# A change to a kernel

A Trainium2 kernel in Tile. Each change is traced through the code before it is run; then its result is given, and at the end why.

## The inputs

From the reference program:

~~~python
kernel_name = 'mk_adj_preln_d1_adj_64_e09971'
def setup_inputs(seed: int = 0):
    np.random.seed(seed)
    _w = jnp.asarray
    def _rec_inputs():
        import jax
        import jax.numpy as jnp
        _gk = jax.random.key(seed)
        x = -0.001547 + 1.001 * jax.random.normal(jax.random.fold_in(_gk, 1), (16, 1024, 64), jnp.float32)
        _a = jax.random.bernoulli(jax.random.fold_in(_gk, 2), 0.00390625, (16, 1024, 1024))
        _a = jnp.logical_or(_a, jnp.swapaxes(_a, -1, -2))
        _a = jnp.logical_or(_a, jnp.eye(1024, dtype=bool))
        _af = _a.astype(jnp.float32)
        adj = _af
        _nm = jnp.ones((16, 1024), dtype=bool)
        nodemask = _nm
        return x, adj, nodemask
    x, adj, nodemask = _rec_inputs()
    def _L0_gnn_setup():
        import jax, jax.numpy as jnp
        import numpy as np
        B, N, C, H = (8, 512, 64, 128)
        T, K = (10, 2)
        TAUS = (0.25, 0.5, 0.75)
        WTS = (0.25, 0.5, 0.25)
        EPS_GIN = 0.0
        AVG_DEG = 32.0
        key = jax.random.key(seed)
        ks = jax.random.split(key, 6)
        x = jax.random.normal(ks[0], (B, N, C), jnp.float32)
        u = jax.random.uniform(ks[1], (B, N, N))
        a = u < AVG_DEG / N
        adj = jnp.maximum(a, jnp.swapaxes(a, 1, 2)).astype(jnp.float32)
        mask = jax.random.bernoulli(ks[2], 0.9, (B, N))
        W1 = jax.random.normal(ks[3], (C, H), jnp.float32) / np.float32(np.sqrt(C))
        b1 = jnp.zeros((H,), jnp.float32)
        W2 = jax.random.normal(ks[4], (H, C), jnp.float32) / np.float32(np.sqrt(H))
        b2 = jnp.zeros((C,), jnp.float32)
        return {'x': x, 'adj': adj, 'mask': mask, 'W1': W1, 'b1': b1, 'W2': W2, 'b2': b2}
    _L0_gnn_all = _L0_gnn_setup()
    _L0_gnn_in = {k: v for k, v in _L0_gnn_all.items() if k in ('W1', 'b1', 'W2', 'b2', )}
    del _L0_gnn_all
    return {
        "x": x,
        "adj": adj,
        "nodemask": nodemask,
        "L0_gnn_W1": _L0_gnn_in["W1"],
        "L0_gnn_b1": _L0_gnn_in["b1"],
        "L0_gnn_W2": _L0_gnn_in["W2"],
        "L0_gnn_b2": _L0_gnn_in["b2"],
    }
~~~

## The kernel

This version passes the check below. Parts that the changes do not touch are left out, as marked.

~~~python
# ... lines 1 to 4 stand in the diff
from concourse._compat import with_exitstack
F32 = mybir.dt.float32
F16 = mybir.dt.float16
BF16 = mybir.dt.bfloat16
FP8 = mybir.dt.float8e4
FP8W = mybir.dt.float8e5
I32 = mybir.dt.int32
U16 = mybir.dt.uint16
U8 = mybir.dt.uint8
AF = mybir.ActivationFunctionType
OP = mybir.AluOpType
AX = mybir.AxisListType
P = 128
N = 1024
C = 64
H = 128
NT = N // P
HALF = 512
WEIGHTS = (0.25, 0.5, 0.25)
EPS = 1e-5
NG = 16
NB = 32
NSEL = 6
# ... lines 28 to 39 stand in the diff
    tc: tile.TileContext,
    x: bass.AP,
    adj: bass.AP,
    nodemask: bass.AP,
    W1: bass.AP,
    b1: bass.AP,
    W2: bass.AP,
    b2: bass.AP,
    cbf: bass.AP,
    cf32: bass.AP,
    ci32: bass.AP,
    out: bass.AP,
):
    nc = tc.nc
    B = x.shape[0]
    assert B % 2 == 0 and x.shape[1:] == (N, C)
    cst = ctx.enter_context(tc.tile_pool(name="cst", bufs=1))
    wk = ctx.enter_context(tc.tile_pool(name="wk", bufs=2))
    psum = ctx.enter_context(tc.tile_pool(name="psum", bufs=1, space=bass.MemoryType.PSUM))
    dram = ctx.enter_context(tc.tile_pool(name="dram", bufs=2, space=bass.MemoryType.DRAM))
    kb = cst.tile([P, BF_AT], BF16, name="kb")
    nc.sync.dma_start(out=kb, in_=cbf[:, :BF_AT])
    kf = cst.tile([P, F32_AT], F32, name="kf")
    nc.sync.dma_start(out=kf, in_=cf32[:, :F32_AT])
    ki = cst.tile([P, ci32.shape[1]], I32, name="ki")
    nc.sync.dma_start(out=ki, in_=ci32)
    (ident16, diff, same, fld0, fld1, fld2, prefix, magic, ones) = (
        kb[:, n * P:(n + 1) * P] for n in range(9)
    )
    fields = (fld0, fld1, fld2)
    iq = kb[:, 9 * P:10 * P]
    ident32 = kf[:, 0:P]
    pick = kf[:, P:P + 124]
    shift = ki[:, 0:1]
    one_i = ki[:, 1:2]
    iota_i = wk.tile([P, N], I32, name="iota_i", tag="skey", bufs=2)
    nc.gpsimd.iota(iota_i, pattern=[[1, N]], base=0, channel_multiplier=0)
    iota = cst.tile([P, N], F16, name="iota")
    nc.vector.tensor_copy(iota, iota_i)
    w1 = cst.tile([C, H], F32, name="w1")
    nc.sync.dma_start(out=w1, in_=W1)
    w2 = cst.tile([H, C], F32, name="w2")
    nc.sync.dma_start(out=w2, in_=W2)
    b1c = cst.tile([H, 1], F32, name="b1c")
    nc.sync.dma_start(out=b1c, in_=b1[:, None])
    b2r = cst.tile([1, C], F32, name="b2r")
    nc.sync.dma_start(out=b2r, in_=b2[None, :])
    ones_r = cst.tile([1, P], F32, name="ones_r")
    nc.vector.memset(ones_r, 1.0)
    eps = cst.tile([P, 1], F32, name="eps")
    nc.vector.memset(eps, EPS)
    table = []
    for n in range(4):
        t = cst.tile([P, 3, 4, P], BF16, name=f"table{n}")
        nc.vector.memset(t, 0.0)
        table.append(t)
    xs, hT, rankT, sorted_d = {}, {}, {}, {}
    first_b = []
    def at_batch(t, b):
        return t[bass.ds(first_b[0] + b, 1)]
    nd, bucket, word_w, maskc = {}, {}, {}, {}
    def prep_pair(pr):
        xt = wk.tile([P, NT, 2, C], F32, name="xt")
        xs[pr] = xt
        for b in range(2):
            nc.sync.dma_start(out=xt[:, :, b, :], in_=at_batch(x, b).rearrange("o (t p) c -> p (o t) c", p=P))
        yield
        rows = xt.rearrange("p t b c -> p (t b) c")
        mean = wk.tile([P, 2 * NT], F32, name="mean")
        nc.vector.tensor_reduce(mean, rows, AX.X, OP.add)
        nc.vector.tensor_scalar(mean, mean, 1.0 / C, None, OP.mult)
        yield
        h = wk.tile([P, 2 * NT, C], F32, name="h", tag="skey", bufs=2)
        nc.vector.tensor_tensor(h, rows, mean[:, :, None].to_broadcast([P, 2 * NT, C]), OP.subtract)
        yield
        sq = wk.tile([P, 2 * NT, C], F32, name="sq", tag="skey", bufs=2)
# ... lines 116 to 126 left out
        for half in range(2):
            tp = psum.tile([P, 4, P], F32, name="tp", tag="pk", bufs=2)
# ... lines 129 to 148 left out
        key, idx = ht, iota
        for s, pairs in exchanges():
# ... lines 151 to 168 left out
            key, idx = k2, i2
        sd = dram.tile([3, P, N], BF16, name="sd")
        sorted_d[pr] = sd
        rest = key
        for n in range(3):
# ... lines 174 to 176 left out
            if n < 2:
                left = wk.tile([P, N], F32, name="left", tag="skey", bufs=2)
                nc.vector.tensor_tensor(left, rest, term, OP.subtract)
                rest = left
# ... lines 181 to 184 left out
        for s, pairs in exchanges():
# ... lines 186 to 196 left out
        for half in range(2):
            tp = psum.tile([P, 4, P], F32, name="tp", tag="pk", bufs=2)
# ... lines 199 to 203 left out
    def prep_batch(b):
# ... lines 205 to 211 left out
        for t in range(NT):
            at = wk.tile([P, N], F32, name="at")
            nc.sync.dma_start(out=at, in_=at_batch(adj, b).rearrange("o n m -> (o n) m")[t * P:(t + 1) * P, :])
            ne = wk.tile([P, N], BF16, name="ne")
            nc.vector.tensor_scalar(ne, at, 0.0, 0.5, OP.is_gt, OP.mult)
            nc.gpsimd.affine_select(
                out=ne[:, t * P:(t + 1) * P], in_=ne[:, t * P:(t + 1) * P], pattern=[[-1, P]],
                compare_op=OP.not_equal, fill=0.0, base=0, channel_multiplier=1,
# ... lines 220 to 226 left out
            many = wk.tile([P, 1], F32, name="many")
# ... lines 228 to 256 left out
        for n, (lo, bits) in enumerate(FIELDS):
# ... lines 258 to 262 left out
        kept = wk.tile([P, NT, N], FP8, name="kept")
# ... lines 264 to 270 left out
    def main(b, background):
        pr, par = divmod(b, 2)
        kept, bk, ww = nd[b], bucket[b], word_w[b]
# ... lines 274 to 282 left out
        coef = wk.tile([P, 2, NSEL, HALF], BF16, name="coef", bufs=1)
        for half in range(2):
            hs = slice(half * HALF, (half + 1) * HALF)
# ... lines 286 to 290 left out
            for n in range(3):
# ... lines 292 to 294 left out
                lo = wk.tile([P, HALF], I32, name="lo", tag="qi", bufs=2)
# ... lines 296 to 301 left out
        agg = []
        for half in range(2):
# ... lines 304 to 309 left out
        def weights(g):
            cs = slice(4 * g, 4 * g + 4)
            wt = wk.tile([P, NT, 4, P], FP8W, name="wt")
            bkb = bk[:, :, cs, None].to_broadcast([P, NT, 4, NB])
            iqb = iq.rearrange("p (o c q) -> p o c q", o=1, q=NB).to_broadcast([P, NT, 4, NB])
            def dst(n):
                return wt[:, :, n, :].rearrange("p t (c q) -> p t c q", q=NB)
            nc.vector.tensor_tensor(dst(0), bkb, iqb, OP.is_lt, saturate=False)
            eq = wk.tile([P, NT, 4, NB], BF16, name="eq", bufs=1)
            nc.vector.tensor_tensor(eq, bkb, iqb, OP.is_equal)
            for n in range(3):
                wb = ww[:, n, :, cs, None].to_broadcast([P, NT, 4, NB])
                nc.gpsimd.tensor_tensor(dst(n + 1), eq, wb, OP.mult, saturate=False)
            return wt
        def pack(wt, half):
# ... lines 325 to 358 left out
        def locate(g, half, s, sel, bits, hot):
            at = psum.tile([P, HALF], F32, name="place")
            nc.tensor.matmul(at, same, sel[:, 0], start=True, stop=False)
            hi = bits.bitcast(BF16).rearrange("p (n two) -> p n two", two=2)[:, :, 1]
            nc.tensor.matmul(at, prefix, hi, start=False, stop=True)
            cand = psum.tile([P, HALF], F32, name="cand")
# ... lines 365 to 373 left out
        def add(g, half, s, val):
            nc.tensor.matmul(
                agg[half], pick[:, 60 - 4 * g:124 - 4 * g], val, start=False,
# ... lines 377 to 381 left out
        for n in range(len(units) + 3):
            if n >= 3:
                g, half, s = units[n - 3]
                add(g, half, s, st.pop(n - 3))
            if 2 <= n < len(units) + 2:
                g, half, s = units[n - 2]
                st[n - 2] = locate(g, half, s, *st.pop(n - 2))
            if 1 <= n < len(units) + 1:
                pk_n, hot = st.pop(n - 1)
                st[n - 1] = (*words(pk_n, hot), hot)
            if n < len(units):
                g, half, s = units[n]
                if s == 0:
                    if half == 0:
                        wt = weights(g)
                    packed = pack(wt, half)
# ... lines 398 to 400 left out
            next(background, None)
        res = wk.tile([P, NT, C], F32, name="res")
        for half in range(2):
            o = wk.tile([C, HALF], F32, name="o", bufs=1)
            nc.scalar.copy(o, agg[half])
            hp = psum.tile([P, HALF], F32, name="hp", tag="pk", bufs=2)
            nc.tensor.matmul(hp, w1, o, start=True, stop=True)
            h1 = wk.tile([P, HALF], F32, name="h1", bufs=1)
            nc.scalar.activation(h1, hp, AF.Relu, bias=b1c)
            yp = psum.tile([P, 4, C], F32, name="yp", tag="pk", bufs=2)
            for t in range(4):
                n = 4 * half + t
                nc.tensor.matmul(yp[:, t], h1[:, t * P:(t + 1) * P], w2, start=True, stop=False)
                nc.tensor.matmul(yp[:, t], ones_r, b2r, start=False, stop=True)
                nc.vector.scalar_tensor_tensor(
                    res[:, n], yp[:, t], maskc[b][:, n:n + 1], xs[pr][:, n, par, :], OP.mult, OP.add
                )
        nc.sync.dma_start(out=at_batch(out, b).rearrange("o (t p) c -> p (o t) c", p=P), in_=res)
    def drain(gen):
        for _ in gen:
            pass
    with tc.For_i(0, B, 2) as first:
        first_b.append(first)
        drain(prep_pair(0))
        for b in range(2):
            drain(prep_batch(b))
            main(b, iter(()))
@with_exitstack
def list_layer(
    ctx: ExitStack,
    tc: tile.TileContext,
    x: bass.AP,
    adj: bass.AP,
    nodemask: bass.AP,
    W1: bass.AP,
    b1: bass.AP,
    W2: bass.AP,
    b2: bass.AP,
    cbf: bass.AP,
    cf32: bass.AP,
    out: bass.AP,
    flag: bass.AP,
):
    nc = tc.nc
    B = x.shape[0]
    assert x.shape[1:] == (N, C)
    cst = ctx.enter_context(tc.tile_pool(name="cst", bufs=1))
    wk = ctx.enter_context(tc.tile_pool(name="wk", bufs=2))
    psum = ctx.enter_context(tc.tile_pool(name="psum", bufs=1, space=bass.MemoryType.PSUM))
# ... lines 450 to 462 stand in the diff
    w2 = cst.tile([H, C], F32, name="w2")
# ... lines 464 to 472 stand in the diff
    nc.vector.memset(eps, EPS)
    quarter = cst.tile([P, 1], F32, name="quarter")
    nc.vector.memset(quarter, 0.25)
    mask = cst.tile([P, B, NT], F32, name="mask")
    mu = wk.tile([P, B, NT], U8, name="mu", bufs=1)
# ... lines 478 to 484 stand in the diff
        for t in range(NT):
            at = wk.tile([P, N], F32, name="at", bufs=2)
# ... lines 487 to 511 stand in the diff
        nc.vector.tensor_scalar(bias, sk, -1.5, -2047.0, OP.mult, OP.add)
        half = wk.tile([P, NT], F32, name="half")
        nc.vector.tensor_scalar(half, sk, 0.5, 1.0, OP.mult, OP.add)
# ... lines 515 to 525 stand in the diff
            dist = wk.tile([P, N], F16, name="dist")
            for n in range(2):
                rk = psum.tile([P, HALF], F32, name="rk", tag="mx", bufs=4)
                last = 4 * n + 3
                for s in range(last + 1):
                    lo = max(s - 4 * n, 0)
                    if s >= 4 * n:
                        nc.tensor.matmul(
                            rk[:, lo * P:(lo + 1) * P], ne[:, s, ts], upper,
                            start=(s == 0), stop=(s == last), skip_group_check=True,
                        )
                        lo += 1
                    if lo < 4:
                        nc.tensor.matmul(
                            rk[:, lo * P:], ne[:, s, ts], full[:, None, :].to_broadcast([P, 4 - lo, P]),
# ... lines 541 to 551 stand in the diff
            for n in range(2):
                kp = psum.tile([P, 4, P], F32, name="kp", tag="mx", bufs=4)
                nc.tensor.matmul(kp, plus, ne[:, 4 * n:4 * n + 4, ts], start=True, stop=False)
                nc.tensor.matmul(kp, minus, rem[:, 4 * n:4 * n + 4, ts], start=False, stop=False)
                for s in range(4):
# ... lines 557 to 729 stand in the diff
    nc.tensor.matmul(fp, worst, ones_col(cst, nc), start=True, stop=True)
    nc.vector.tensor_scalar(flag, fp, 0.0, None, OP.is_gt)
def ones_col(pool, nc):
# ... lines 733 to 738 stand in the diff
    while p < size:
        k = p
        while k >= 1:
            for j in range(k % p, size - k, 2 * k):
                for i in range(min(k, size - j - k)):
                    if (i + j) // (2 * p) == (i + j + k) // (2 * p) and i + j + k < n:
                        pairs.append((i + j, i + j + k))
            k //= 2
        p *= 2
    live, used = set(outs), []
    for a, b in reversed(pairs):
        if a in live or b in live:
# ... lines 751 to 757 stand in the diff
    tc: tile.TileContext,
    x: bass.AP,
    adj: bass.AP,
    nodemask: bass.AP,
    W1: bass.AP,
    b1: bass.AP,
    W2: bass.AP,
    b2: bass.AP,
    cbf: bass.AP,
    cf32: bass.AP,
    ci32: bass.AP,
    out: bass.AP,
):
    keep = ctx.enter_context(tc.tile_pool(name="keep", bufs=1))
    flag = keep.tile([1, 1], I32, name="flag")
    list_layer(tc, x, adj, nodemask, W1, b1, W2, b2, cbf, cf32, out, flag)
    full = tc.nc.values_load(flag[0:1, 0:1], min_val=0, max_val=1)
    with tc.If(full > 0):
        dense_layer(tc, x, adj, nodemask, W1, b1, W2, b2, cbf, cf32, ci32, out)
def constants():
    import ml_dtypes
    import numpy as np
    k, m = np.arange(P)[:, None], np.arange(P)[None, :]
    block = k // NB == m // NB
    kk, mm = k % NB, m % NB
    mats = [
        k == m,
        1.0 * (k == m) - 1.0 * (block & (kk == mm + 1)),
        block,
        *(block & (mm >= lo) & (mm < lo + bits) for lo, bits in FIELDS),
        block * (0.5 * (kk < mm) + 0.25 * (kk == mm)),
        block * float(1 << 23),
        np.ones((P, P)),
        np.broadcast_to(mm, (P, P)),
    ]
    cbf = np.concatenate([np.asarray(a, np.float32) for a in mats], 1).astype(ml_dtypes.bfloat16)
    pick = np.arange(124)[None, :] - 60 == np.arange(P)[:, None] // NB
    cf32 = np.concatenate([np.eye(P), pick], 1).astype(np.float32)
    pos = np.arange(P) % NB
    inside = sum(np.where((pos >= lo) & (pos < lo + bits), pos - lo, 0) for lo, bits in FIELDS)
# ... lines 798 to 810 stand in the diff
    import concourse.bacc as bacc
    from concourse.bass_utils import run_bass_kernel_spmd
    cbf, cf32, ci32 = constants()
    given = {
        "x": x, "adj": adj, "nodemask": np.asarray(nodemask).view(np.uint8),
        "w1": L0_gnn_W1, "b1": L0_gnn_b1, "w2": L0_gnn_W2, "b2": L0_gnn_b2,
        "cbf": cbf, "cf32": cf32, "ci32": ci32,
    }
    nc = bacc.Bacc("TRN2", target_bir_lowering=False, num_devices=1)
    arrays, args = {}, []
    for name, a in given.items():
        a = np.ascontiguousarray(a)
        arrays[f"in_{name}_dram"] = a
        args.append(nc.dram_tensor(f"in_{name}_dram", a.shape, mybir.dt.from_np(a.dtype), kind="ExternalInput").ap())
    args.append(nc.dram_tensor("out_dram", tuple(x.shape), F32, kind="ExternalOutput").ap())
    with tile.TileContext(nc) as tc:
        quantile_graph_layer(tc, *args)
    r = run_bass_kernel_spmd(nc, [arrays], core_ids=[0])
    return r.results[0]["out_dram"]
~~~

## The check

Each version is built for the chip and then run in the instruction-level simulator with its race detector on. The run must end, and the outputs must be finite and agree with the reference within bounds. A version can fail by a data race, a semaphore race, a deadlock, NaN or inf, wrong values, a read of memory that it has not written, or a refusal by the build. The simulator fills memory that was never written with NaN and refuses most reads of bytes that still belong to an earlier tile. Tile gives a tile its slot at its first write; tiles of one tag take their slots in the order in which the code first writes them, while other ready work may be reordered; a deadlock over slots is found when the kernel is built.

## Change 1, to the kernel above

~~~diff
--- before.py
+++ after.py
@@ -1,4 +1,5 @@
 from contextlib import ExitStack
+from itertools import chain
 import concourse.bass as bass
 import concourse.tile as tile
 from concourse import mybir
@@ -28,12 +29,19 @@
 FIELDS = ((0, 11), (11, 11), (22, 10))
 CAP = 24
 TOP = 19
-SLOTS = CAP + 1
+CAPS = (13, 11, 11, 10, 9, 8, 7, 6)
+CLASSES = (((0,), 13), ((1, 2, 3), 11), ((4, 5), 9), ((6, 7), 7))
+MANY = 10
+FEW = 32
+GROUP = 8
+KEYS = NT * 33
+PASSED = (0, 24, 40, 56, 72, 80, 88, 96, 104)
 BIG = 3.0e38
 BF_AT = 10 * P
-BF_COLS = 8 * P + 32
+BF_COLS = 11 * P + 33
 F32_AT = P + 124
-F32_COLS = P + 4 + TOP
+F32_PARTS = (0, P, P + 4, P + 4 + TOP, P + 28 + TOP, P + 36 + TOP, P + 44 + TOP, P + 44 + TOP + GROUP // 4)
+F32_COLS = F32_PARTS[-1]
 @with_exitstack
 def dense_layer(
     ctx: ExitStack,
@@ -450,13 +458,20 @@
     dram = ctx.enter_context(tc.tile_pool(name="dram", bufs=2, space=bass.MemoryType.DRAM))
     kb = cst.tile([P, BF_COLS], BF16, name="kb")
     nc.sync.dma_start(out=kb, in_=cbf[:, BF_AT:BF_AT + BF_COLS])
-    ident16, ones16, base = kb[:, 0:P], kb[0:1, P:2 * P], kb[0:1, 2 * P:4 * P]
-    kw = cst.tile([P, 4 * P + 32], FP8W, name="kw")
-    nc.vector.tensor_copy(kw, kb[:, 4 * P:8 * P + 32], saturate=False)
+    ident16, ones16, base = kb[:, 0:P], kb[:, P:2 * P], kb[0:1, 2 * P:2 * P + KEYS + 1]
+    minus16, before16 = kb[:, 5 * P:6 * P], kb[:, 6 * P:7 * P]
+    kw = cst.tile([P, 4 * P + 33], FP8W, name="kw")
+    nc.vector.tensor_copy(kw, kb[:, 7 * P:11 * P + 33], saturate=False)
     plus, minus, upper, full, nibble = (*(kw[:, n * P:(n + 1) * P] for n in range(4)), kw[:, 4 * P:])
     kf = cst.tile([P, F32_COLS], F32, name="kf")
     nc.sync.dma_start(out=kf, in_=cf32[:, F32_AT:F32_AT + F32_COLS])
-    ident32, tau4, place = kf[:, 0:P], kf[:, P:P + 4], kf[:, P + 4:P + 4 + TOP]
+    ident32, tau4, place, desc, cap, row, shift = (
+        kf[:, lo:hi] for lo, hi in zip(F32_PARTS, F32_PARTS[1:])
+    )
+    iota_i = wk.tile([P, N], I32, name="iota_i", tag="at", bufs=2)
+    nc.gpsimd.iota(iota_i, pattern=[[1, N]], base=0, channel_multiplier=0)
+    iota = cst.tile([P, N], F16, name="iota")
+    nc.vector.tensor_copy(iota, iota_i)
     w1 = cst.tile([P, H], F32, name="w1")
     for n in range(2):
         nc.sync.dma_start(out=w1[n * C:(n + 1) * C], in_=W1)
@@ -464,9 +479,8 @@
     nc.sync.dma_start(out=w2, in_=W2)
     b1c = cst.tile([H, 1], F32, name="b1c")
     nc.sync.dma_start(out=b1c, in_=b1[:, None])
-    b2r = cst.tile([1, 8, C], F32, name="b2r")
-    for n in range(8):
-        nc.sync.dma_start(out=b2r[:, n], in_=b2[None, :])
+    b2r = cst.tile([1, C], F32, name="b2r")
+    nc.sync.dma_start(out=b2r, in_=b2[None, :])
     ones_r = cst.tile([1, P], F32, name="ones_r")
     nc.vector.memset(ones_r, 1.0)
     eps = cst.tile([P, 1], F32, name="eps")
@@ -478,7 +492,12 @@
     nc.sync.dma_start(out=mu, in_=nodemask.rearrange("b (t p) -> p b t", p=P))
     nc.vector.tensor_copy(mask, mu)
     over = cst.tile([P, 2, B, NT], F32, name="over")
-    neT, nbs, rems, lists, coefs = {}, {}, {}, {}, {}
+    place_of = cst.tile([P, B, NT], I32, name="place_of")
+    neT, nbs, rems, perms = {}, {}, {}, {}
+    pack = cst.tile([P, NT, KEYS + 1], F16, name="pack")
+    nc.vector.tensor_scalar(pack[:, :, KEYS], row, 1.0, None, OP.add)
+    lists, coefs, tables, ys = {}, {}, {}, {}
+    group_idx, group_num, group_tab = {}, {}, {}
     def load(b):
         ne = wk.tile([P, NT, N], FP8, name="ne", bufs=2)
         neT[b] = ne
@@ -487,25 +506,30 @@
             nc.sync.dma_start(out=at, in_=adj[b, t * P:(t + 1) * P, :])
             sg = wk.tile([P, N], BF16, name="sg")
             nc.scalar.activation(sg, at, AF.Sign)
-            nc.gpsimd.affine_select(
-                out=sg[:, t * P:(t + 1) * P], in_=sg[:, t * P:(t + 1) * P], pattern=[[-1, P]],
-                compare_op=OP.not_equal, fill=0.0, base=0, channel_multiplier=1,
-            )
-            tp = psum.tile([P, NT, P], BF16, name="tp")
-            for s in range(NT):
-                nc.tensor.transpose(tp[:, s], sg[:, s * P:(s + 1) * P], ident16)
-            nc.scalar.activation(ne[:, :, t * P:(t + 1) * P], tp, AF.Relu, saturate=False)
-            yield
-        nb = psum.tile([P, 2, NT], F32, name="nb", tag="misc")
+            for n in range(2):
+                tp = psum.tile([P, 4, P], F32, name="tp", tag="mx", bufs=4)
+                for s in range(4):
+                    m = 4 * n + s
+                    nc.tensor.matmul(
+                        tp[:, s], sg[:, m * P:(m + 1) * P], ident16, start=(s == 0), stop=(s == 3 and t // 4 != n),
+                        skip_group_check=True,
+                    )
+                if t // 4 == n:
+                    nc.tensor.matmul(tp[:, t % 4], minus16, ident16, start=False, stop=True, skip_group_check=True)
+                nc.scalar.activation(
+                    ne[:, 4 * n:4 * n + 4, t * P:(t + 1) * P], tp, AF.Relu, saturate=False
+                )
+            yield 0.1
+        nb = psum.tile([P, NT], F32, name="nb", tag="misc")
         for t in range(NT):
             for s in range(NT):
                 nc.tensor.matmul(
-                    nb[:, 0, t:t + 1], ne[:, s, t * P:(t + 1) * P], full[:, 0:1], start=(s == 0), stop=(s == NT - 1)
+                    nb[:, t:t + 1], ne[:, s, t * P:(t + 1) * P], full[:, 0:1], start=(s == 0), stop=(s == NT - 1)
                 )
         sk = wk.tile([P, NT], I32, name="sk")
-        nc.vector.tensor_scalar(sk, nb[:, 0], 1.0, None, OP.add)
+        nc.vector.tensor_scalar(sk, nb, 1.0, None, OP.add)
         many = wk.tile([P, NT], F32, name="many")
-        nc.vector.tensor_scalar(many, nb[:, 0], 10.0, None, OP.is_gt)
+        nc.vector.tensor_scalar(many, nb, 10.0, None, OP.is_gt)
         nc.vector.tensor_scalar(sk, sk, 1, None, OP.logical_shift_right)
         nc.vector.tensor_tensor(many, many, mask[:, b], OP.mult)
         bias = wk.tile([P, NT], F32, name="bias")
@@ -515,11 +539,11 @@
         nc.vector.tensor_tensor(half, half, many, OP.mult)
         nc.vector.tensor_scalar(half, half, 1.0, None, OP.subtract)
         nbs[b] = bias, half
-        yield
+        yield 1.4
     def drop(b):
         ne = neT[b]
         bias, half = nbs.pop(b)
-        rem = wk.tile([P, NT, N], FP8, name="rem")
+        rem = wk.tile([P, NT, N], BF16, name="rem", tag="wide", bufs=1)
         rems[b] = rem
         for t in range(NT):
             ts = slice(t * P, (t + 1) * P)
@@ -541,11 +565,10 @@
                             start=(s == 0 and n == 1), stop=False, skip_group_check=True,
                         )
                 nc.scalar.activation(dist[:, n * HALF:(n + 1) * HALF], rk, AF.Abs, bias=bias[:, t:t + 1])
-            nc.vector.tensor_scalar(rem[:, t], dist, half[:, t:t + 1], None, OP.is_equal, saturate=False)
-            yield
+            nc.vector.tensor_scalar(rem[:, t], dist, half[:, t:t + 1], None, OP.is_equal)
+            yield 0.5
     def keep(b):
         ne, rem = neT.pop(b), rems.pop(b)
-        keys = wk.tile([P, NT, CAP], F32, name="keys")
         for t in range(NT):
             ts = slice(t * P, (t + 1) * P)
             kept = wk.tile([P, NT, P], FP8, name="kept")
@@ -557,173 +580,328 @@
                     at = (4 * n + s) * P
                     nc.tensor.matmul(kp[:, s], rem[:, t, at:at + P], minus, start=False, stop=(s == 3))
                 nc.scalar.activation(kept[:, 4 * n:4 * n + 4], kp, AF.Relu, saturate=False)
-            code = psum.tile([P, 2 * P], F32, name="code")
-            nc.tensor.matmul(code, ones16, base, start=True, stop=False)
+            code = psum.tile([P, NT, 33], F32, name="code", tag="code", bufs=2)
             for s in range(NT):
-                nc.tensor.matmul(code[:, 32 * s:32 * s + 32], kept[:, s], nibble, start=False, stop=(s == NT - 1))
-            rest = wk.tile([P, 2 * P], F32, name="rest", bufs=1)
-            left = code
-            for n in range(3):
-                top = keys[:, t, 8 * n:8 * n + 8]
-                nc.vector.max(top, left)
-                if n < 2:
-                    nc.vector.match_replace(rest, top, left, 0.0)
+                nc.tensor.matmul(
+                    code[:, s], kept[:, s], nibble, start=(s == 0), stop=(s == NT - 1), skip_group_check=True
+                )
+            nc.scalar.copy(pack[:, t, :KEYS], code.rearrange("p s k -> p (s k)"))
+            yield 0.1
+    def order(b):
+        num = wk.tile([P, NT], F32, name="num")
+        nc.vector.tensor_reduce(num, pack[:, :, :KEYS].rearrange("p t (s k) -> p t s k", k=33)[:, :, :, 32], AX.X, OP.add)
+        nc.vector.tensor_scalar(over[:, 0, b], num, float(CAP - 1), None, OP.subtract)
+        nc.vector.tensor_scalar(num, num, float(CAP - 1), None, OP.min)
+        shape = [P, NT, CAP]
+        num_b, desc_b = num[:, :, None].to_broadcast(shape), desc[:, None, :].to_broadcast(shape)
+        same = wk.tile(shape, BF16, name="same")
+        nc.vector.tensor_tensor(same, num_b, desc_b, OP.is_equal)
+        more = wk.tile(shape, BF16, name="more")
+        nc.vector.tensor_tensor(more, num_b, desc_b, OP.is_gt)
+        yield 1.5
+        ps = psum.tile([P, NT + 1, CAP], F32, name="ps", tag="misc")
+        for t in range(NT):
+            nc.tensor.matmul(
+                ps, ones16, more[:, t:t + 1].to_broadcast([P, NT + 1, CAP]), start=(t == 0), stop=False
+            )
+        for t in range(NT - 1):
+            nc.tensor.matmul(
+                ps[:, t + 1:NT], ones16, same[:, t:t + 1].to_broadcast([P, NT - 1 - t, CAP]),
+                start=False, stop=False,
+            )
+        nc.tensor.matmul(ps[:, :NT], before16, same, start=False, stop=True)
+        at = wk.tile(shape, F32, name="at_e", bufs=1)
+        nc.vector.tensor_tensor(at, ps[:, :NT], same, OP.mult)
+        place_f = wk.tile([P, NT], F32, name="place_f")
+        nc.vector.tensor_reduce(place_f, at, AX.X, OP.add)
+        nc.vector.tensor_scalar(place_of[:, b], place_f, float(N - 1), 0.0, OP.min, OP.max)
+        nc.vector.tensor_tensor(
+            at, ps[:, NT:].to_broadcast(shape), row[:, :, None].to_broadcast(shape), OP.is_le
+        )
+        numP = wk.tile([P, NT], F32, name="numP")
+        nc.vector.tensor_reduce(numP, at[:, :, 1:], AX.X, OP.add)
+        nc.vector.tensor_scalar(numP, numP, -1.0, float(CAP - 1), OP.mult, OP.add)
+        nc.vector.tensor_tensor(over[:, 1, b], numP, cap, OP.subtract)
+        yield 2.2
+        perm = wk.tile([P, NT, N], BF16, name="perm", tag="wide", bufs=1)
+        for t in range(NT):
+            nc.vector.tensor_scalar(perm[:, t], iota, place_f[:, t:t + 1], None, OP.is_equal)
+            yield 0.45
+        perms[b] = perm, numP
+    def collect(b):
+        perm, numP = perms.pop(b)
+        keys = wk.tile([P, PASSED[-1]], F32, name="keys")
+        found = wk.tile([P, PASSED[-1] + NT], F32, name="found")
+        for k in range(NT):
+            flat = psum.tile([P, KEYS + 1], F32, name="codeP", tag="code", bufs=2)
+            code = flat[:, :KEYS].rearrange("p (s k) -> p s k", k=33)
+            nc.tensor.matmul(flat, ones16[0:1], base, start=True, stop=False)
+            for t in range(NT):
+                nc.tensor.matmul(flat, perm[:, t, k * P:(k + 1) * P], pack[:, t], start=False, stop=(t == NT - 1))
+            nc.scalar.copy(found[:, PASSED[-1] + k:PASSED[-1] + k + 1], flat[:, KEYS:])
+            left = code[:, :, :32]
+            rest = wk.tile([P, NT, 32], F32, name="rest", bufs=1)
+            lo, hi = PASSED[k], PASSED[k + 1]
+            for at in range(lo, hi, 8):
+                nc.vector.max(keys[:, at:at + 8], left)
+                if at + 8 < hi:
+                    nc.vector.match_replace(rest, keys[:, at:at + 8], left, 0.0)
                     left = rest
-            yield
-        nc.vector.tensor_scalar(over[:, 0, b], keys[:, :, CAP - 1], 256.0, None, OP.is_ge)
-        kI = wk.tile([P, NT, CAP], I32, name="kI")
+            yield 0.45 * (hi - lo) / 4 - 0.45
+        kI = wk.tile([P, PASSED[-1]], I32, name="kI")
         nc.vector.tensor_copy(kI, keys)
-        at = wk.tile([P, NT, CAP], I32, name="at_i")
+        at = wk.tile([P, PASSED[-1]], I32, name="at_i")
         nc.vector.tensor_scalar(at, kI, 255, None, OP.bitwise_and)
         nc.vector.tensor_scalar(at, at, -4, 1021, OP.mult, OP.add)
-        yield
-        cand = wk.tile([P, NT, 4, CAP], F32, name="cand", bufs=1)
+        cand = wk.tile([P, 4, PASSED[-1]], F32, name="cand", bufs=1)
         for e in range(4):
-            bit = wk.tile([P, NT, CAP], I32, name="bit")
+            bit = wk.tile([P, PASSED[-1]], I32, name="bit")
             nc.vector.tensor_scalar(bit, kI, 11 - e, 1, OP.logical_shift_right, OP.bitwise_and)
-            nc.vector.scalar_tensor_tensor(cand[:, :, e], at, float(e), bit, OP.add, OP.mult)
-        yield
-        found = wk.tile([P, NT, CAP], F32, name="found", bufs=1)
-        for t in range(NT):
-            left = cand[:, t].rearrange("p e s -> p (e s)")
-            for n in range(3):
-                top = found[:, t, 8 * n:8 * n + 8]
-                nc.vector.max(top, left)
-                if n < 2:
-                    nc.vector.match_replace(left, top, left, 0.0)
-            yield
-        nc.vector.tensor_copy(over[:, 1, b], found[:, :, CAP - 1])
-        each = wk.tile([P, NT, CAP - 1], F32, name="each")
-        nc.vector.tensor_scalar(each, found[:, :, :CAP - 1], 0.0, None, OP.is_gt)
-        cnt = wk.tile([P, NT], F32, name="cnt")
-        nc.vector.tensor_reduce(cnt, each, AX.X, OP.add)
-        idx = wk.tile([P, NT, CAP - 1], I32, name="idx")
-        nc.vector.tensor_scalar(idx, found[:, :, :CAP - 1], float(N), 0.0, OP.min, OP.max)
+            nc.vector.scalar_tensor_tensor(cand[:, e], at, float(e), bit, OP.add, OP.mult)
+        yield 3.0
+        for k in range(NT):
+            lo, hi = PASSED[k], PASSED[k + 1]
+            left = cand[:, :, lo:hi]
+            for at in range(lo, hi, 8):
+                nc.vector.max(found[:, at:at + 8], left)
+                if at + 8 < hi:
+                    nc.vector.match_replace(left, found[:, at:at + 8], left, 0.0)
+            yield 0.25 * (hi - lo) / 4 - 0.25
+        idx = wk.tile([P, PASSED[-1] + NT], I32, name="idx", bufs=4)
+        nc.vector.tensor_scalar(idx, found, float(N), 0.0, OP.min, OP.max)
         lists[b] = idx
-        yield
-        at4 = wk.tile([P, NT, 4], F32, name="at4")
+        grp, at = divmod(b, GROUP)
+        if at == 0:
+            group_idx[grp] = wk.tile([P, GROUP // 4, CAP], I32, name="gidx", bufs=1)
+            group_num[grp] = wk.tile([P, GROUP // 4], F32, name="gnum", bufs=1)
+        rows = slice(FEW * (at % 4), FEW * (at % 4) + FEW)
+        nc.sync.dma_start(out=group_idx[grp][rows, at // 4, :CAP - 1], in_=idx[0:FEW, 0:CAP - 1])
+        nc.sync.dma_start(out=group_idx[grp][rows, at // 4, CAP - 1:], in_=idx[0:FEW, PASSED[-1]:PASSED[-1] + 1])
+        nc.sync.dma_start(out=group_num[grp][rows, at // 4:at // 4 + 1], in_=numP[0:FEW, 0:1])
+        if b % 2 == 0:
+            coefs[b // 2] = wk.tile([P, 2, NT, MANY], F32, name="coef", bufs=3)
+        weights(coefs[b // 2][:, b % 2], numP, NT, MANY)
+        yield 1.5
+    def weights(coef, num, n, top):
+        at4 = wk.tile([P, n, 4], F32, name=f"at4_{n}")
         nc.vector.tensor_tensor(
-            at4, cnt[:, :, None].to_broadcast([P, NT, 4]), tau4[:, None, :].to_broadcast([P, NT, 4]), OP.mult
+            at4, num[:, :, None].to_broadcast([P, n, 4]), tau4[:, None, :].to_broadcast([P, n, 4]), OP.mult
         )
-        hat = wk.tile([P, NT, TOP, 4], F32, name="hat", bufs=1)
-        for t in range(NT):
-            nc.vector.tensor_tensor(
-                hat[:, t], at4[:, t, None, :].to_broadcast([P, TOP, 4]),
-                place[:, :, None].to_broadcast([P, TOP, 4]), OP.subtract,
-            )
+        hat = wk.tile([P, n, top, 4], F32, name=f"hat_{n}", bufs=1)
+        nc.vector.tensor_tensor(
+            hat, at4[:, :, None, :].to_broadcast([P, n, top, 4]),
+            place[:, None, :top, None].to_broadcast([P, n, top, 4]), OP.subtract,
+        )
         nc.scalar.activation(hat, hat, AF.Abs)
         nc.scalar.activation(hat, hat, AF.Relu, bias=quarter, scale=-0.25)
-        coef = wk.tile([P, NT, TOP], F32, name="coef")
         nc.vector.tensor_reduce(coef, hat, AX.X, OP.add)
-        coefs[b] = coef
-        yield
-    feats = {}
     none = cst.tile([1, C], F32, name="none")
     nc.vector.memset(none, BIG)
     def normalize(b):
-        xt = wk.tile([P, NT, C], F32, name="xt", bufs=3)
+        xt = wk.tile([P, NT, C], F32, name="xt", tag="xr", bufs=2)
         nc.sync.dma_start(out=xt, in_=x[b].rearrange("(t p) c -> p t c", p=P))
         mean = wk.tile([P, NT], F32, name="mean")
         nc.vector.tensor_reduce(mean, xt, AX.X, OP.add)
         nc.vector.tensor_scalar(mean, mean, 1.0 / C, None, OP.mult)
-        h = wk.tile([P, NT, C], F32, name="h", bufs=3)
+        h = wk.tile([P, NT, C], F32, name="h", bufs=2)
         nc.vector.tensor_tensor(h, xt, mean[:, :, None].to_broadcast([P, NT, C]), OP.subtract)
-        yield
-        sq = wk.tile([P, NT, C], F32, name="sq", bufs=1)
+        yield 1.6
+        sq = wk.tile([P, NT, C], F32, name="sq", tag="res", bufs=1)
         nc.scalar.activation(sq, h, AF.Square)
         var = wk.tile([P, NT], F32, name="var")
         nc.vector.tensor_reduce(var, sq, AX.X, OP.add)
         nc.scalar.activation(var, var, AF.Sqrt, bias=eps, scale=1.0 / C)
         nc.vector.reciprocal(var, var)
-        yield
+        yield 0.9
         nc.vector.tensor_tensor(h, h, var[:, :, None].to_broadcast([P, NT, C]), OP.mult)
         nc.vector.tensor_scalar(h, h, 0.0, None, OP.max)
-        htab = dram.tile([1 + N, C], F32, name="htab", bufs=3)
-        nc.sync.dma_start(out=htab[0:1], in_=none)
-        nc.sync.dma_start(out=htab[1:].rearrange("(t p) c -> p t c", p=P), in_=h)
-        feats[b] = xt, h, htab
-        yield
-    def aggregate(b):
-        xt, h, htab = feats.pop(b)
-        idx, coef = lists.pop(b), coefs.pop(b)
-        g = wk.tile([P, SLOTS, NT, C], F32, name="g")
-        for t in range(NT):
-            for s in range(CAP - 1):
-                nc.gpsimd.indirect_dma_start(
-                    out=g[:, s, t], out_offset=None, in_=htab,
-                    in_offset=bass.IndirectOffsetOnAxis(ap=idx[:, t, s:s + 1], axis=0),
-                )
-        nc.scalar.copy(g[:, CAP - 1], h)
-        agg = psum.tile([P, NT, C], F32, name="agg")
-        nc.tensor.matmul(agg, ident32, h, start=True, stop=False)
-        yield
-        where, spare = list(range(CAP)), SLOTS - 1
-        for lo, hi, low, high in NETWORK:
+        grp, at = divmod(b, GROUP)
+        if at == 0:
+            group_tab[grp] = dram.tile([GROUP, 1 + N, C], F32, name="gtab", bufs=2)
+        tables[b] = dram.tile([1 + N, C], F32, name="htab", bufs=4)
+        for tab in (tables[b], group_tab[grp][at]):
+            nc.sync.dma_start(out=tab[0:1], in_=none)
+            nc.sync.dma_start(out=tab[1:].rearrange("(t p) c -> p t c", p=P), in_=h)
+        yield 1.2
+    gathered = {}
+    def y_rows(b):
+        if b not in ys:
+            ys[b] = dram.tile([N, C], F32, name="yd", bufs=B)
+        return ys[b]
+    def fetch(m):
+        for tiles, slots in CLASSES:
+            n = len(tiles)
+            g = wk.tile([P, slots + 1, 2, n, C], F32, name=f"g{tiles[0]}")
+            gathered[m, tiles] = g
+            for k in tiles:
+                for h in range(2):
+                    idx, tab = lists[2 * m + h], tables[2 * m + h]
+                    for s in (*range(CAPS[k] - 1), slots - 1):
+                        at = PASSED[-1] + k if s == slots - 1 else PASSED[k] + s
+                        nc.gpsimd.indirect_dma_start(
+                            out=g[:, s, h, k - tiles[0]], out_offset=None, in_=tab,
+                            in_offset=bass.IndirectOffsetOnAxis(ap=idx[:, at:at + 1], axis=0),
+                        )
+    def sort(g, slots, top, coef, acc):
+        nc.tensor.matmul(acc, ident32, g[:, slots - 1], start=True, stop=False)
+        shape = [P] + list(g.shape[2:])
+        where, spare = list(range(slots)), slots
+        cost = 0.15 + shape[-1] * shape[-2] * (shape[-3] if len(shape) > 3 else 1) / 960
+        for lo, hi, low, high in NETWORKS[slots]:
             pa, pb = where[lo], where[hi]
             if low and high:
                 nc.vector.tensor_tensor(g[:, spare], g[:, pa], g[:, pb], OP.min)
                 nc.vector.tensor_tensor(g[:, pb], g[:, pa], g[:, pb], OP.max)
                 where[lo], spare = spare, pa
-            elif low:
-                nc.vector.tensor_tensor(g[:, pa], g[:, pa], g[:, pb], OP.min)
+                yield 2 * cost
             else:
-                nc.vector.tensor_tensor(g[:, pb], g[:, pa], g[:, pb], OP.max)
-            yield
-        for s in range(TOP):
+                to = pa if low else pb
+                nc.vector.tensor_tensor(g[:, to], g[:, pa], g[:, pb], OP.min if low else OP.max)
+                yield cost
+        for s in range(top):
             v = g[:, where[s]]
-            nc.vector.tensor_tensor(v, v, coef[:, :, s:s + 1].to_broadcast([P, NT, C]), OP.mult)
-            nc.tensor.matmul(agg, ident32, v, start=False, stop=(s == TOP - 1))
-            yield
-        o = wk.tile([P, NT, C], F32, name="o", bufs=1)
-        nc.scalar.copy(o, agg)
-        tp = psum.tile([P, 4, P], F32, name="ot", tag="misc")
-        for n in range(4):
-            nc.tensor.transpose(tp[:, n], o[:, 2 * n:2 * n + 2].rearrange("p t c -> p (t c)"), ident32)
-        ot = wk.tile([P, 4, P], F32, name="ot_s", bufs=1)
+            nc.vector.tensor_tensor(v, v, coef(s).to_broadcast(shape), OP.mult)
+            nc.tensor.matmul(acc, ident32, v, start=False, stop=(s == top - 1))
+            yield cost
+    def aggregate(m):
+        coef = coefs.pop(m)
+        o = wk.tile([P, 2, NT, C], F32, name="o", bufs=1)
+        for tiles, slots in CLASSES:
+            lo, n = tiles[0], len(tiles)
+            g = gathered.pop((m, tiles))
+            for k in tiles:
+                if CAPS[k] < slots:
+                    nc.vector.memset(g[:, CAPS[k] - 1:slots - 1, :, k - lo], BIG)
+            acc = psum.tile([P, 2, n, C], F32, name="acc", tag="agg")
+            yield from sort(g, slots, wanted(slots), lambda s: coef[:, :, lo:lo + n, s:s + 1], acc)
+            nc.scalar.copy(o[:, :, lo:lo + n], acc)
+        for h in range(2):
+            b = 2 * m + h
+            y = wk.tile([P, NT, C], F32, name="y", bufs=1)
+            yield from mlp(o[:, h], NT, y)
+            yd = y_rows(b)
+            nc.sync.dma_start(out=yd[FEW:P], in_=y[FEW:P, 0])
+            nc.sync.dma_start(out=yd[P:].rearrange("(t p) c -> p t c", p=P), in_=y[:, 1:])
+    def mlp(o, n, y):
+        half = n // 2
+        tp = psum.tile([P, half, P], F32, name="ot", tag="misc")
+        for m in range(half):
+            nc.tensor.transpose(tp[:, m], o[:, 2 * m:2 * m + 2].rearrange("p t c -> p (t c)"), ident32)
+        ot = wk.tile([P, half, P], F32, name=f"ot{n}", bufs=1)
         nc.scalar.copy(ot, tp)
-        yield
-        yp = psum.tile([P, NT, C], F32, name="yp", tag="agg")
-        nc.tensor.matmul(yp, ones_r, b2r, start=True, stop=False)
-        for n in range(2):
-            hp = psum.tile([P, 4, P], F32, name="hp", tag="misc")
-            nc.tensor.matmul(hp, w1[n * C:(n + 1) * C], ot[n * C:(n + 1) * C], start=True, stop=True)
-            h1 = wk.tile([P, 4, P], F32, name="h1")
+        yield 0.0
+        hs = []
+        for p in range(2):
+            hp = psum.tile([P, half, P], F32, name="hp", tag="misc")
+            nc.tensor.matmul(hp, w1[p * C:(p + 1) * C], ot[p * C:(p + 1) * C], start=True, stop=True)
+            h1 = wk.tile([P, half, P], F32, name=f"h1{n}")
             nc.scalar.activation(h1, hp, AF.Relu, bias=b1c)
-            for m in range(4):
-                nc.tensor.matmul(yp[:, 2 * m + n], h1[:, m], w2, start=False, stop=(n == 1 and m == 3))
-            yield
+            hs.append(h1)
+            yield 0.0
+        yp = psum.tile([P, n, C], F32, name="yp", tag="misc")
+        nc.tensor.matmul(yp, ones_r, b2r[:, None, :].to_broadcast([1, n, C]), start=True, stop=False)
+        for p in range(2):
+            for m in range(half):
+                nc.tensor.matmul(yp[:, 2 * m + p], hs[p][:, m], w2, start=False, stop=(p == 1 and m == half - 1))
+        nc.scalar.copy(y, yp)
+        yield 0.0
+    def fetch_group(grp):
+        n = GROUP // 4
+        raw, tab = group_idx.pop(grp), group_tab.pop(grp).rearrange("b n c -> (b n) c")
+        off = wk.tile([P, n, CAP], I32, name="goff", bufs=1)
+        nc.vector.tensor_tensor(off, raw, shift[:, :, None].to_broadcast([P, n, CAP]), OP.add)
+        idx = wk.tile([P, n, CAP], I32, name="gat", bufs=1)
+        nc.vector.tensor_scalar(idx, off, float(GROUP * (1 + N) - 1), 0.0, OP.min, OP.max)
+        g = wk.tile([P, CAP + 1, n, C], F32, name="gg", bufs=1)
+        gathered["group", grp] = g
+        for k in range(n):
+            for s in range(CAP):
+                nc.gpsimd.indirect_dma_start(
+                    out=g[:, s, k], out_offset=None, in_=tab,
+                    in_offset=bass.IndirectOffsetOnAxis(ap=idx[:, k, s:s + 1], axis=0),
+                )
+    def aggregate_group(grp):
+        n = GROUP // 4
+        g = gathered.pop(("group", grp))
+        coef = wk.tile([P, n, TOP], F32, name="gcoef", bufs=1)
+        weights(coef, group_num.pop(grp), n, TOP)
+        yield 1.0
+        acc = psum.tile([P, n, C], F32, name="gacc", tag="agg")
+        yield from sort(g, CAP, TOP, lambda s: coef[:, :, s:s + 1], acc)
+        o = wk.tile([P, n, C], F32, name="go", bufs=1)
+        nc.scalar.copy(o, acc)
+        y = wk.tile([P, n, C], F32, name="gy", bufs=1)
+        yield from mlp(o, n, y)
+        for b in range(GROUP):
+            nc.sync.dma_start(out=y_rows(GROUP * grp + b)[0:FEW], in_=y[FEW * (b % 4):FEW * (b % 4 + 1), b // 4])
+    def finish(b):
+        xr = wk.tile([P, NT, C], F32, name="xr", bufs=2)
+        nc.sync.dma_start(out=xr, in_=x[b].rearrange("(t p) c -> p t c", p=P))
+        yn = wk.tile([P, NT, C], F32, name="yn", bufs=2)
+        for t in range(NT):
+            nc.gpsimd.indirect_dma_start(
+                out=yn[:, t], out_offset=None, in_=ys[b],
+                in_offset=bass.IndirectOffsetOnAxis(ap=place_of[:, b, t:t + 1], axis=0),
+            )
+        yield 0.0
         res = wk.tile([P, NT, C], F32, name="res", bufs=1)
-        nc.vector.tensor_tensor(res, yp, mask[:, b, :, None].to_broadcast([P, NT, C]), OP.mult)
-        nc.vector.tensor_tensor(res, res, xt, OP.add)
+        nc.vector.tensor_tensor(res, yn, mask[:, b, :, None].to_broadcast([P, NT, C]), OP.mult)
+        nc.vector.tensor_tensor(res, res, xr, OP.add)
         nc.sync.dma_start(out=out[b].rearrange("(t p) c -> p t c", p=P), in_=res)
-        yield
-    def weave(main, steps, side, side_steps):
-        done = 0
-        for n, _ in enumerate(main):
-            while done * steps < (n + 1) * side_steps and side is not None:
-                done += 1
-                if next(side, side) is side:
+        yield 1.4
+    def weave(main, total, side, side_total):
+        done = spent = 0.0
+        for cost in main:
+            done += cost / total
+            while side is not None and spent / side_total < done:
+                got = next(side, None)
+                if got is None:
                     side = None
+                else:
+                    spent += got
         for _ in side or ():
             pass
     def both(*gens):
         gens = list(gens)
         while gens:
             for g in list(gens):
-                if next(g, g) is g:
+                got = next(g, None)
+                if got is None:
                     gens.remove(g)
                 else:
-                    yield
+                    yield got
     def prepare(b):
-        if b < B:
-            yield from both(drop(b), load(b + 1) if b + 1 < B else iter(()), normalize(b))
-            yield from keep(b)
-    for _ in load(0):
-        pass
-    for _ in prepare(0):
-        pass
-    for b in range(B):
-        weave(aggregate(b), len(NETWORK) + TOP + 5, prepare(b + 1), 40)
+        yield from both(drop(b), load(b + 1) if b + 1 < B else iter(()), normalize(b))
+        yield from keep(b)
+        yield from order(b)
+        yield from collect(b)
+    def drain(*gens):
+        for g in gens:
+            for _ in g:
+                pass
+    drain(load(0), prepare(0), prepare(1))
+    pairs, per = B // 2, GROUP // 2
+    ready, waiting = [], []
+    for m in range(pairs + 1):
+        begun = [finish(b) for b in ready[:2]]
+        ready = ready[2:]
+        for g in begun:
+            next(g)
+        work = []
+        if m < pairs:
+            if m % per == per - 1:
+                fetch_group(m // per)
+                work.append(aggregate_group(m // per))
+            fetch(m)
+        if m:
+            work.append(aggregate(m - 1))
+            waiting += [2 * m - 2, 2 * m - 1]
+        side = chain(*(prepare(b) for b in (2 * m + 2, 2 * m + 3) if b < B))
+        weave(chain(*work, *begun, (1.0,)), 115.0 if m else 1.0, side, 85.0)
+        grouped = GROUP * ((m + 1) // per)
+        ready += [b for b in waiting if b < grouped]
+        waiting = [b for b in waiting if b >= grouped]
+    drain(*(finish(b) for b in ready))
     worst = wk.tile([P, 1], F32, name="worst")
     nc.vector.tensor_reduce(worst, over.rearrange("p a b t -> p (a b t)"), AX.X, OP.max)
     fp = psum.tile([1, 1], F32, name="fp", tag="misc")
@@ -733,6 +911,8 @@
     t = pool.tile([P, 1], F32, name="ones_c")
     nc.vector.memset(t, 1.0)
     return t
+def wanted(n):
+    return -(-3 * (n - 1) // 4) + 1
 def network(n, outs):
     size = 1 << (n - 1).bit_length()
     pairs, p = [], 1
@@ -751,7 +931,7 @@
             used.append((a, b, a in live, b in live))
             live |= {a, b}
     return used[::-1]
-NETWORK = network(CAP, range(TOP))
+NETWORKS = {n: network(n, range(wanted(n))) for n in (CAP, *(slots for _, slots in CLASSES))}
 @with_exitstack
 def quantile_graph_layer(
     ctx: ExitStack,
@@ -798,13 +978,23 @@
     ci32 = np.stack([30 - inside, np.ones(P)], 1).astype(np.int32)
     upper = 1.0 * (k < m) + 2048.0 * (k == m)
     nibble = sum(2.0 ** (11 - e) * (np.arange(P)[:, None] == 4 * np.arange(32)[None, :] + e) for e in range(4))
-    base = np.broadcast_to(255 - np.arange(2 * P), (P, 2 * P))
+    nibble = np.concatenate([nibble, np.ones((P, 1))], 1)
+    base = 255 - np.arange(2 * P).reshape(NT, 32)
+    base = np.concatenate([base, np.zeros((NT, 1))], 1).reshape(1, -1)
+    base = np.concatenate([base, np.zeros((1, 3 * P - KEYS))], 1)
     eye, ones = np.eye(P), np.ones((P, P))
-    lists = np.concatenate([eye, ones, base, eye, -eye, upper, ones, nibble], 1)
+    lists = np.concatenate(
+        [eye, ones, np.broadcast_to(base, (P, 3 * P)), -eye, 1.0 * (k < m), eye, -eye, upper, ones, nibble], 1
+    )
     cbf = np.concatenate([cbf, lists.astype(ml_dtypes.bfloat16)], 1)
+    p, t = np.arange(P)[:, None], np.arange(NT)[None, :]
+    cap = np.where((p < FEW) & (t == 0), CAP, np.asarray(CAPS)[None, :]) - 1
     tau4 = np.broadcast_to([0.25, 0.5, 0.5, 0.75], (P, 4))
     place = np.broadcast_to(np.arange(TOP), (P, TOP))
-    cf32 = np.concatenate([cf32, np.eye(P), tau4, place], 1).astype(np.float32)
+    desc = np.broadcast_to(CAP - 1 - np.arange(CAP), (P, CAP))
+    shift = (4 * np.arange(GROUP // 4)[None, :] + p // FEW) * (1 + N)
+    parts = [np.eye(P), tau4, place, desc, cap, P * t + p, shift]
+    cf32 = np.concatenate([cf32, *parts], 1).astype(np.float32)
     return cbf, cf32, ci32
 def kernel(x, adj, nodemask, L0_gnn_W1, L0_gnn_b1, L0_gnn_W2, L0_gnn_b2):
     import numpy as np
~~~

### Trace

**Step 1. The hunks in order.**
- Constants: CAPS, CLASSES, PASSED; BF_COLS = 11P+33, F32_COLS = 193.
- Constant slices: `minus16`, `before16`, `base` (265 columns), `kw` of 545 columns, `desc/cap/row/shift`, `iota`.
- `load`: the PE transpose becomes matmuls into F32 `tp`, tag "mx", bufs=4.
- `drop`: `rem` becomes BF16, tag "wide", bufs=1.
- `keep`: writes `pack`. `order` is new: sort positions and `perm`, also tag "wide".
- `collect`: permuted codes, index lists, and small DMAs into group tiles.
- `normalize`: `xt` takes tag "xr" bufs=2; `sq` takes tag "res" bufs=1; DRAM tables.
- `fetch`, `sort`, `aggregate`, `mlp`, the group versions, and `finish` (`xr` bufs=2, `yn` bufs=2, `res` bufs=1).
- `weave` by cost, and a new driver loop over pairs.
- Host constants.

**Step 2. Constant offsets.** `lists` is eye (0), ones (P), base (2P..5P), -eye (5P), k<m (6P), then eye, -eye, upper, ones and nibble from 7P. The slices `kb[:, 5*P:6*P]`, `6P:7P` and `7P:11P+33` agree. The base row is 264 + 120 = 384 columns. The F32 parts have widths 128, 4, 19, 24, 8, 8, 2 = 193, which also agrees.

**Step 3. PSUM.** "mx" 4 banks, "code" 2 (265·4 = 1060 B each), "misc" 1 and "agg" 1 make 8. The largest `acc` is 2·3·64·4 = 1536 B and `yp` is 2048 B, each within a bank. In `tp`, `start=(s == 0)` clears the bits of the bank. The later column blocks overwrite, and the `minus16` matmul adds onto block t%4. The Trainium skill's PSUM page gives exactly that behaviour for flag-less matmuls.

**Step 4. SBUF.** In bytes, each tile padded to 32:
- cst: 2912+576+800+2048+512+256+32+256+512+32+32+512+1024+512+4256+256+32 = 14560.
- wk, load to keep: mu 128, at 8192, sg 4096, ne 16384, four small 256, wide 16384, dist 4096, kept 2048 = 51584.
- order and collect: 64+2304+128+832+896+1024+1664+1664+832+1792+224+1920 = 13344.
- weights 2208; mean and var 128; xr 4096, h 4096, res 2048 = 12576.
- g tiles: 14336+36864+20480+16384 = 88064. Then o 4096, y 2048, ot8 2048, h18 4096, ot2 and h12 1536, goff and gat 384, gg 12800, gcoef 160, go and gy 1024, yn 4096, worst 64 = 32352.
- wk total 197920. With cst and the 32-byte flag: 212512, against about 212,800. It fits by about 300 bytes.

**Step 5. Do the values hold?** In `order`, `desc` is 23-j, so `more` counts nodes with a larger list, and `ps` holds the descending position. `numP` is 23 minus the count of thresholds at or below `row`, which is the count at that position. Code sums reach 3840 = 15·256 and positions 1024, both exact in F16. Key decode: 1021 - 4·(255-i) = 1+4i, plus e, which is the row past `none`. `wanted` gives 10, 9, 7, 6 and 19, within MANY and TOP. Slots CAPS[k]-1..slots-2 are filled by `memset(..., BIG)` (slot 9 for k=3). Nothing is wrong here.

**Step 6. Are the moved reads written first?** `found` columns 0..103 come from `max`, 104..111 from `scalar.copy`. The group tiles get four row blocks by two columns over eight batches. Batches 6 and 7 are prepared at m=2 and `fetch_group(0)` runs at m=3. `gnum` of group 1 is first written in `collect(8)`, on the side of m=3. `aggregate_group(0)` reads the old one before its first yield, and it is first in `work`. `yd` rows 0..31 come from the group and 32..1023 from `aggregate`; `finish(0)` begins at m=4, after both.

**Step 7. The "wide" tag.** `rem(b)` is last read in `keep(b)`, `perm(b)` is written in `order(b)` and read in `collect(b)`, and `rem(b+1)` follows in the chained `prepare`. One slot suffices.

**Step 8. The "xr" tag at m = 4.** The list `ready` first fills at the end of m=3, with 0..5. At m=4 `begun = [finish(0), finish(1)]`, and `next(g)` runs each up to `yield 0.0`. Each writes its `xr = wk.tile(..., name="xr", bufs=2)` by DMA. Both slots of tag "xr" are now held. The last read of each is `tensor_tensor(res, res, xr, OP.add)`, in the second half of `finish`.

The weave runs `chain(*work, *begun, (1.0,))`, so those second halves come after all of `aggregate(3)`. The side holds `prepare(10)` and `prepare(11)`. After the first main yield, `spent / side_total < done` holds and the side advances. `both(drop(10), load(11), normalize(10))` goes round robin, so `normalize(10)` starts at the third side step, with `xt` under `tag="xr", bufs=2`. Its load needs the slot of `xr(0)`.

**Step 9. Can `finish(0)` release that slot?** By data alone it could: `yn`, `mask` and `xr` do not depend on `prepare(10)`. But it first writes `res = wk.tile(..., name="res", bufs=1)`. On its next turn `normalize(10)` runs `sq = wk.tile(..., tag="res", bufs=1)` and `activation(sq, h, AF.Square)`. That write stands about six side steps in, costing a few units of 85, while `finish(0)` resumes near the end of main. So in tag "res", `sq(10)` comes before `res(0)`, and first writes of a tag keep code order.

The chain is: `res(0)` comes after `sq(10)`; `sq(10)` reads `h(10)`; `h(10)` reads `xt(10)`; `xt(10)` needs the slot of `xr(0)`; `xr(0)` is released only after the add into `res(0)`. The cycle closes.

**Step 10. Is there an escape?** No third "xr" slot exists, and `xr(1)` is released behind `res(1)`, later still. Could the cycle need an unlucky schedule? Ready work may be reordered, but both tag orders are fixed by the code. With B = 16, iteration m=4 has both `begun` and a side. Iterations 0..3 have `begun` empty, so they pass.

**Step 11. Remaining places.** The `g` tiles have two slots and `fetch(m)` reuses those of m-2. `idx` bufs=4 covers two pairs. The 3-D inputs to `max` and the bf16/f16 operand mix are not settled by any printed line; no fault is rested on them.

**Step 12. Weighing.** The SBUF sum is narrow but fits, and the values agree. The crossed slots of "xr" and "res" at m=4 close a cycle on every schedule. The forecast is that the build stops with a deadlock over slots.

Verdict before the run: it deadlocks (chance of passing: 6 in 100).

### Result

The version deadlocked.

~~~text
DeadlockException: Deadlock detected!
Tile xt_12852 (needed by I-12853, InstDMACopy from kernel.py::702) is waiting for a slot of tag 'xr' of pool 'wk' (bufs=2); all of that tag's slots are held by xr_12294, xr_12321.
Tile yn_14899 (needed by I-14902, InstDMACopy from kernel.py::842) is waiting for a slot of tag 'yn' (without tag= or offset=, a tile's tag is its name) of pool 'wk' (bufs=2); all of that tag's slots are held by yn_12296, yn_12323.
Tile idx_18999 (needed by I-19000, InstTensorScalarPtr from kernel.py::671) is waiting for a slot of tag 'idx' (without tag= or offset=, a tile's tag is its name) of pool 'wk' (bufs=4); all of that tag's slots are held by idx_13791, idx_14753, idx_16394, idx_17356.
If the tiles on a line above must be live at the same time, raise bufs= for their tag or give some of them another tag.
  line 1016, in kernel: with tile.TileContext(nc) as tc:
~~~

## Trying a fix

Steps 8 and 9 found this fault: `xt_12852` is the load of `normalize(10)`, and `xr_12294` and `xr_12321` belong to `finish(0)` and `finish(1)`. The `yn` and `idx` lines follow from it. The repair must let no "xr" slot stay held across a yield.

~~~diff
--- before.py
+++ after.py
@@ -836,6 +836,4 @@
             nc.sync.dma_start(out=y_rows(GROUP * grp + b)[0:FEW], in_=y[FEW * (b % 4):FEW * (b % 4 + 1), b // 4])
     def finish(b):
-        xr = wk.tile([P, NT, C], F32, name="xr", bufs=2)
-        nc.sync.dma_start(out=xr, in_=x[b].rearrange("(t p) c -> p t c", p=P))
         yn = wk.tile([P, NT, C], F32, name="yn", bufs=2)
         for t in range(NT):
@@ -845,4 +843,6 @@
             )
         yield 0.0
+        xr = wk.tile([P, NT, C], F32, name="xr", bufs=2)
+        nc.sync.dma_start(out=xr, in_=x[b].rearrange("(t p) c -> p t c", p=P))
         res = wk.tile([P, NT, C], F32, name="res", bufs=1)
         nc.vector.tensor_tensor(res, yn, mask[:, b, :, None].to_broadcast([P, NT, C]), OP.mult)
~~~

In code order `xt`, `sq`, `xr` and `res` are now each written and last read between two yields, so "xr" and "res" no longer cross. `yn` holds two tiles, both finished in the same weave, and `idx` slots free once `fetch` runs. No space is added. The remaining risk is a numerical or operand fault that the deadlock hid, since no run has got past it. Chance of passing: 75 in 100.

The patched version passed the check.

The run confirms that the cycle is gone with `bufs=` as it was; the patched version was not run on a chip. The patch cures the fault. It gives up the `xr` load issued before `aggregate`; the `yn` gathers stay early. "The repair must let no "xr" slot stay held" is too strong: accumulating in place in `yn`, without `res` in `finish`, would break the same cycle, though no run tested that.

## Why change 1 failed

The stated rule decides the case: tiles of one tag are first written in code order, so a tile whose release needs a later place in a second tag can block on work that stands in between. Before the change `xt`, `sq` and `res` each had a tag of its own. `xt` had three slots, and the residual was read from that same `xt`, so this cycle could not form.

On a chip. The build stops while the instructions are being ordered, so no program exists and nothing reaches a chip.

The trace in hindsight. Steps 8 and 9 decided it, and they hold. The 'res' edge of step 9 follows from the code and is not printed in the message.

Step 4's sum recounts to 14560 + 197920 + 32 = 212512 bytes, about 300 below the limit of about 212,800. Step 5's values 10, 9, 7, 6 and 19 and step 6's batch timing also recount.

Step 11 left the 3-D inputs to `max` and the mixed dtypes open. The patched version keeps those lines, so the check accepts them. It also keeps the space sum and the single 'wide' slot of step 7.

To carry over. When a generator is started early and finished after interleaved work, list every tile it holds across the yield, and check whether the interleaved work needs the same tag. Then check whether the holder's release needs a second tag that the interleaved work takes first.
